# A change to a kernel

A Trainium2 kernel in Tile for eight cores. Each change is traced through the code before it is run; then its result is given, and at the end why.

## The reference

~~~python
import numpy as np
import jax
import jax.numpy as jnp
def _softmax(x, axis=-1):
    return jax.nn.softmax(x, axis=axis)
def _gelu(x):
    return jax.nn.gelu(x, approximate=True)
def _silu(x):
    return jax.nn.silu(x)
def _sigmoid(x):
    return jax.nn.sigmoid(x)
def _layernorm(x, axis=-1, eps=1e-05):
    m = jnp.mean(x, axis=axis, keepdims=True)
    v = jnp.var(x, axis=axis, keepdims=True)
    return (x - m) / jnp.sqrt(v + eps)
def _scatter_add(tgt, idx, src, axis=0):
    return tgt.at[idx].add(src)
def _segment_sum(src, seg, n):
    return jax.ops.segment_sum(src, seg, n)
kernel_name = 'mk_adj_resnorm_d1_adj_r2_bd391c'
def setup_float32(seed: int=0):
    np.random.seed(seed)
    _w = jnp.asarray
    def _rec_inputs():
        import jax
        import jax.numpy as jnp
        _gk = jax.random.key(0)
        x = -0.0004039 + 1 * jax.random.normal(jax.random.fold_in(_gk, 1), (64, 128, 384), jnp.float32)
        _w = (1.0 + jnp.arange(128, dtype=jnp.float32)) ** (-0.5)
        _w = _w / _w.mean()
        _pij = jnp.clip(0.125 * _w[:, None] * _w[None, :], 0.0, 1.0)
        _a = jax.random.uniform(jax.random.fold_in(_gk, 2), (64, 128, 128)) < _pij
        _af = _a.astype(jnp.float32)
        adj = _af
        return (x, adj)
    x, adj = _rec_inputs()
    def _L0_gnn_setup():
        import jax, jax.numpy as jnp
        import numpy as np
        B, S, H, L = (32, 256, 384, 2)
        def _layer_norm(z, a, b, eps=0.001):
            mu = jnp.mean(z, axis=-1, keepdims=True)
            sigma = jnp.std(z, axis=-1, keepdims=True, ddof=1)
            return (z - mu) / (sigma + eps) * a + b
        key = jax.random.key(0)
        ks = jax.random.split(key, 6)
        hidden_state = jax.random.normal(ks[0], (B, S, H), dtype=jnp.float32)
        adjacency_matrix = (jax.random.uniform(ks[1], (B, S, S)) < 0.2).astype(jnp.float32)
        W_left = 0.05 * jax.random.normal(ks[2], (L, H, H), dtype=jnp.float32)
        W_right = 0.05 * jax.random.normal(ks[3], (L, H, H), dtype=jnp.float32)
        W_lin = 0.05 * jax.random.normal(ks[4], (L, H, H), dtype=jnp.float32)
        b_lin = jnp.zeros((L, H), dtype=jnp.float32)
        ln_a = jnp.ones((L, H), dtype=jnp.float32)
        ln_b = jnp.zeros((L, H), dtype=jnp.float32)
        return {'hidden_state': hidden_state, 'adjacency_matrix': adjacency_matrix, 'W_left': W_left, 'W_right': W_right, 'W_lin': W_lin, 'b_lin': b_lin, 'ln_a': ln_a, 'ln_b': ln_b}
    _L0_gnn_all = _L0_gnn_setup()
    _L0_gnn_in = {k: v for k, v in _L0_gnn_all.items() if k in ('W_left', 'W_right', 'W_lin', 'b_lin', 'ln_a', 'ln_b')}
    del _L0_gnn_all
    return {'x': x, 'adj': adj, 'L0_gnn_W_left': _L0_gnn_in['W_left'], 'L0_gnn_W_right': _L0_gnn_in['W_right'], 'L0_gnn_W_lin': _L0_gnn_in['W_lin'], 'L0_gnn_b_lin': _L0_gnn_in['b_lin'], 'L0_gnn_ln_a': _L0_gnn_in['ln_a'], 'L0_gnn_ln_b': _L0_gnn_in['ln_b']}
def reference_float32(x, adj, L0_gnn_W_left, L0_gnn_W_right, L0_gnn_W_lin, L0_gnn_b_lin, L0_gnn_ln_a, L0_gnn_ln_b):
    import jax
    import jax.numpy as jnp
    def _L0_gnn_ref(hidden_state, adjacency_matrix, W_left, W_right, W_lin, b_lin, ln_a, ln_b):
        import jax, jax.numpy as jnp
        import numpy as np
        B, S, H, L = (32, 256, 384, 2)
        def _layer_norm(z, a, b, eps=0.001):
            mu = jnp.mean(z, axis=-1, keepdims=True)
            sigma = jnp.std(z, axis=-1, keepdims=True, ddof=1)
            return (z - mu) / (sigma + eps) * a + b
        temper = float(np.sqrt(H))
        adj = adjacency_matrix
        adj_tri = jnp.triu(adj, k=1)
        diag_mask = jnp.triu(adj, k=0) - adj_tri
        h = hidden_state
        for l in range(L):
            m_left = jnp.einsum('bsh,oh->bso', h, W_left[l])
            m_right = jnp.einsum('bsh,oh->bso', h, W_right[l])
            u_left = jnp.einsum('bih,bjh->bij', h, m_left) / temper
            u_right = jnp.einsum('bih,bjh->bij', h, m_right) / temper
            u = u_left * adj_tri + u_left * diag_mask + u_right * jnp.swapaxes(adj_tri, 1, 2)
            delta_exp_u = jnp.exp(u) * adj
            attention = delta_exp_u / (jnp.sum(delta_exp_u, axis=2, keepdims=True) + 1e-10)
            h_lin = jnp.einsum('bsh,oh->bso', h, W_lin[l]) + b_lin[l]
            ctx = jnp.matmul(attention, h_lin)
            h = jax.nn.relu(_layer_norm(ctx, ln_a[l], ln_b[l]))
        return h
    x = _layernorm(x + _L0_gnn_ref(x, adj, L0_gnn_W_left, L0_gnn_W_right, L0_gnn_W_lin, L0_gnn_b_lin, L0_gnn_ln_a, L0_gnn_ln_b), axis=-1)
    return x
_drawn_inputs = setup_float32
def setup_float32(seed=0):
    import zlib
    import numpy as np
    out = dict(_drawn_inputs(seed))
    spreads = {'L0_gnn_b_lin': (0.0, 0.1), 'L0_gnn_ln_a': (1.0, 0.2), 'L0_gnn_ln_b': (0.0, 0.1)}
    factors = {}
    for name, (base, spread) in spreads.items():
        noise = np.random.default_rng([zlib.crc32(name.encode()), seed]).standard_normal(out[name].shape)
        drawn = base * np.exp(spread * noise) if base else spread * noise
        out[name] = jnp.asarray(drawn.astype(out[name].dtype))
    for name, factor in factors.items():
        out[name] = (out[name] * factor).astype(out[name].dtype)
    return out
def setup_inputs():
    return {k: jnp.asarray(v).astype(jnp.bfloat16) for k, v in setup_float32(0).items()}
def reference(**inputs):
    out = reference_float32(**{k: v.astype(jnp.float32) for k, v in inputs.items()})
    return jax.tree.map(lambda v: v.astype(jnp.bfloat16), out)
~~~

## The kernel

This version passes the check below. Lines that stand in the diff are not repeated here, as marked.

~~~python
from concourse import bass, mybir
from concourse.libnrt import (
    PhysicalAddress,
    get_dma_mask_from_physical,
    logical_to_physical_core_id,
)
# ... lines 7 to 12 stand in the diff
S = 128
# ... lines 14 to 52 stand in the diff
        adjin = ins["adj"][:, :, :].rearrange("b s h -> s b h")
        nc.vector.memset(zeros[:], 0.0)
        nc.sync.dma_start(out=xt[0][:], in_=xin[:, 0:2, :])
        nc.scalar.dma_start(out=wl[0][:], in_=wview("L0_gnn_W_left", 0))
# ... lines 57 to 68 stand in the diff
        nc.sync.dma_start(out=wn[1][:], in_=wview("L0_gnn_W_lin", 1))
        nc.gpsimd.dma_start(out=blin[1][:], in_=ins["L0_gnn_b_lin"][1, :].partition_broadcast(S))
        nc.gpsimd.dma_start(out=ab1[:, 0, :], in_=ins["L0_gnn_ln_a"][1, :].partition_broadcast(S))
# ... lines 72 to 263 stand in the diff
                    if rank == 0:
                        inc = 0
                        for r in range(1, 8):
                            src = logical_to_physical_core_id(first + r, 0)
# ... lines 268 to 274 stand in the diff
                            )
# ... lines 276 to 296 stand in the diff
~~~

## The check

Each version is built for the chip and then run in the instruction-level simulator with its race detector on. The run must end, and the outputs must be finite and agree with the reference within bounds. A version can fail by a data race, a semaphore race, a deadlock, NaN or inf, wrong values, a read of memory that it has not written, or a refusal by the build. The simulator fills memory that was never written with NaN and refuses most reads of bytes that still belong to an earlier tile. Tile gives a tile its slot at its first write; tiles of one tag take their slots in the order in which the code first writes them, while other ready work may be reordered; a deadlock over slots is found when the kernel is built. The race detector takes semaphore waits and drains, with what follows from them, as order. Queue order serves between TensorE's matmuls and transposes, except in the row-tile case below; on another engine it does not order a compute instruction's write after an earlier compute instruction's read, whatever the distance. It also counts as data races, when nothing orders them, two engines on one PSUM bank and 32-partition quadrant, reads included; two matmuls from different row tiles of one tiling mode into one bank and quadrant; and two Pool instructions in which different Q7 cores both read or both write the same 16 partitions, the cores being counted from each operand's start partition. A wait on an engine's compute instruction covers its earlier compute instructions. Most reads of SBUF or PSUM bytes last written under another tensor's name are refused, padding included.

## Change 1, to the kernel above

~~~diff
--- before.py
+++ after.py
@@ -7,6 +7,7 @@
 from concourse.masks import make_identity
 AF = mybir.ActivationFunctionType
 OP = mybir.AluOpType
+ET = mybir.EngineType
 F32 = mybir.dt.float32
 BF = mybir.dt.bfloat16
 H = 384
@@ -14,39 +15,103 @@
 B = 8
 KC = 3
 NP = B // 2
+JOBS = ((0, 0), (0, 1), (0, 2), (1, 0), (0, 3), (1, 1), (1, 2), (1, 3))
+HOP = 0.2
 def input_shard_spec():
     cores = ("core_a", "core_b", "hbm")
     return {"x": (cores, None, None), "adj": (cores, None, None)}
+class Bank:
+    def __init__(self):
+        self.left = 0
+        self.slot = None
+        self.end = 0.0
+class Step:
+    def __init__(self, eng, cost, fn, deps, banks, prio, at):
+        self.eng, self.cost, self.fn = eng, cost, fn
+        self.deps, self.banks, self.prio, self.at = deps, banks, prio, at
+        self.end = None
+class Plan:
+    def __init__(self, banks):
+        self.steps = []
+        self.prio = 0
+        self.nbanks = banks
+    def add(self, eng, cost, fn, deps=(), banks=(), at=0.0):
+        s = Step(eng, cost, fn, [d for d in deps if d is not None], list(banks), (self.prio, len(self.steps)), at)
+        for b in s.banks:
+            b.left += 1
+        self.steps.append(s)
+        return s
+    def order(self):
+        free = {}
+        slots = [0.0] * self.nbanks
+        todo = list(self.steps)
+        done = []
+        while todo:
+            cand = {}
+            open_slots = [(t, i) for i, t in enumerate(slots) if t is not None]
+            for s in todo:
+                if any(d.end is None for d in s.deps):
+                    continue
+                est = max(free.get(s.eng, 0.0), s.at)
+                for d in s.deps:
+                    est = max(est, d.end + (0.05 if d.eng == s.eng else HOP))
+                need = [b for b in s.banks if b.slot is None]
+                if need:
+                    if not open_slots:
+                        continue
+                    est = max(est, min(open_slots)[0] + HOP)
+                cand.setdefault(s.eng, []).append((est, s))
+            best = None
+            for eng, lst in cand.items():
+                t0 = min(e for e, _ in lst)
+                e, s = min(((e, s) for e, s in lst if e <= t0 + 0.1), key=lambda v: v[1].prio)
+                if best is None or e < best[0]:
+                    best = (e, s)
+            e, s = best
+            for b in s.banks:
+                if b.slot is None:
+                    t, i = min((t, i) for i, t in enumerate(slots) if t is not None)
+                    b.slot = i
+                    slots[i] = None
+            s.end = e + s.cost
+            free[s.eng] = s.end
+            for b in s.banks:
+                b.left -= 1
+                b.end = max(b.end, s.end)
+                if b.left == 0:
+                    slots[b.slot] = b.end
+            todo.remove(s)
+            done.append(s)
+        return done
 def kernel(tc, ins, outs):
     nc = tc.nc
     out = outs[0]
     temper = float(H) ** 0.5
+    PE, ACT, DVE, POOL, SEND = "pe", "act", "dve", "pool", "send"
     with (
         tc.tile_pool(name="const", bufs=1) as const,
-        tc.tile_pool(name="work", bufs=2) as work,
-        tc.tile_pool(name="small", bufs=4) as small,
         tc.tile_pool(name="ps", bufs=1, space=bass.MemoryType.PSUM) as ps,
     ):
-        nc.scalar.preload_act_table_set("natural_log_exp_and_others")
-        recv = const.tile([S, 8, B, H], BF, name="recv")
-        xt = [const.tile([S, 2, H], BF, name=f"xt{g}") for g in range(NP)]
-        adj = const.tile([S, B, S], BF, name="adj")
-        adjT = [const.tile([S, 2, S], BF, name=f"adjT{g}") for g in range(NP)]
-        mlr = [const.tile([S, 2, 2, S], BF, name=f"mlr{g}") for g in range(NP)]
-        wl = [const.tile([S, KC, H], BF, name=f"wl{l}") for l in range(2)]
-        wr = [const.tile([S, KC, H], BF, name=f"wr{l}") for l in range(2)]
-        wn = [const.tile([S, KC, H], BF, name=f"wn{l}") for l in range(2)]
-        wT = [const.tile([S, KC, H], BF, name=f"wT{l}") for l in range(2)]
-        blin = [const.tile([S, H], BF, name=f"blin{l}") for l in range(2)]
-        ab1 = const.tile([S, 2, H], BF, name="ab1")
-        ab0 = const.tile([6, S], BF, name="ab0")
-        ab0T = const.tile([S, 6], F32, name="ab0T")
-        ident = const.tile([S, S], BF, name="ident")
-        zeros = const.tile([S, 4 * S], BF, name="zeros")
-        tiny = const.tile([S, 1], F32, name="tiny")
-        eps5 = const.tile([S, 1], F32, name="eps5")
-        def pst(shape, dt, tag, bufs):
-            return ps.tile(shape, dt, name=tag, tag=tag, bufs=bufs)
+        def sb(shape, dt, name):
+            return const.tile(shape, dt, name=name)
+        recv = sb([S, 8, B, H], BF, "recv")
+        xt = [sb([S, 2, H], BF, f"xt{g}") for g in range(NP)]
+        adj = [sb([S, 4, S], BF, f"adj{g}") for g in range(2)]
+        adjT = [sb([S, 2, S], BF, f"adjT{g}") for g in range(NP)]
+        mlr = [sb([S, 2, 2, S], BF, f"mlr{g}") for g in range(NP)]
+        wl = [sb([S, KC, H], BF, f"wl{l}") for l in range(2)]
+        wr = [sb([S, KC, H], BF, f"wr{l}") for l in range(2)]
+        wn = [sb([S, KC, H], BF, f"wn{l}") for l in range(2)]
+        wT = [sb([S, KC, H], BF, f"wT{l}") for l in range(2)]
+        blin = [sb([S, H], BF, f"blin{l}") for l in range(2)]
+        ab1 = sb([S, 2, H], BF, "ab1")
+        ab0 = sb([6, S], BF, "ab0")
+        ab0T = sb([S, 6], F32, "ab0T")
+        ident = sb([S, S], BF, "ident")
+        zeros = sb([S, 4 * S], BF, "zeros")
+        tiny = sb([S, 1], F32, "tiny")
+        eps5 = sb([S, 1], F32, "eps5")
+        bank = [ps.tile([S, 4 * S], F32, name=f"bank{i}", tag=f"bank{i}") for i in range(8)]
         def wview(name, l):
             return ins[name][l, :, :].rearrange("(k p) h -> p k h", p=S)
         xin = ins["x"][:, :, :].rearrange("b s h -> s b h")
@@ -57,12 +122,14 @@
         nc.sync.dma_start(out=wr[0][:], in_=wview("L0_gnn_W_right", 0))
         make_identity(nc, ident[:])
         nc.scalar.dma_start(out=wn[0][:], in_=wview("L0_gnn_W_lin", 0))
-        nc.sync.dma_start(out=adj[:], in_=adjin)
+        nc.sync.dma_start(out=xt[1][:], in_=xin[:, 2:4, :])
+        nc.sync.dma_start(out=adj[0][:], in_=adjin[:, 0:4, :])
         nc.gpsimd.dma_start(out=blin[0][:], in_=ins["L0_gnn_b_lin"][0, :].partition_broadcast(S))
-        nc.sync.dma_start(out=xt[1][:], in_=xin[:, 2:4, :])
+        nc.scalar.preload_act_table_set("natural_log_exp_and_others")
         nc.gpsimd.dma_start(out=ab0[0:3, :], in_=ins["L0_gnn_ln_a"][0, :].rearrange("(k p) -> k p", p=S))
         nc.gpsimd.dma_start(out=ab0[3:6, :], in_=ins["L0_gnn_ln_b"][0, :].rearrange("(k p) -> k p", p=S))
         nc.sync.dma_start(out=xt[2][:], in_=xin[:, 4:6, :])
+        nc.sync.dma_start(out=adj[1][:], in_=adjin[:, 4:8, :])
         nc.sync.dma_start(out=xt[3][:], in_=xin[:, 6:8, :])
         nc.sync.dma_start(out=wl[1][:], in_=wview("L0_gnn_W_left", 1))
         nc.sync.dma_start(out=wr[1][:], in_=wview("L0_gnn_W_right", 1))
@@ -72,192 +139,397 @@
         nc.gpsimd.dma_start(out=ab1[:, 1, :], in_=ins["L0_gnn_ln_b"][1, :].partition_broadcast(S))
         nc.gpsimd.memset(tiny[:], 1e-36)
         nc.gpsimd.memset(eps5[:], 1e-5)
-        warm = pst([S, 4 * S], F32, "q", 2)
-        for _ in range(8):
-            nc.tensor.matmul(out=warm[:], lhsT=zeros[:, 0:S], rhs=zeros[:], start=True, stop=True)
-        def small_t(w):
-            return small.tile([S, w], F32, name=f"s{w}", tag=f"s{w}", bufs=16)
-        def evac(eng, dst, src):
-            if eng is nc.scalar:
-                nc.scalar.copy(dst, src)
+        plan = Plan(8)
+        add = plan.add
+        def f32v(b, w):
+            return bank[b.slot][:, 0:w]
+        def bfv(b, w):
+            return bank[b.slot][:].bitcast(BF)[:, 0:w]
+        def load(at):
+            return add("dma", 0.0, lambda: None, at=at)
+        d_x = [load(t) for t in (3.2, 6.6, 8.6, 10.0)]
+        d_wl0, d_wr0, d_wn0 = load(4.1), load(5.0), load(6.0)
+        d_adj = [load(7.6), load(9.4)]
+        d_blin0, d_ab0 = load(7.8), load(8.2)
+        d_wl1, d_wr1, d_wn1 = load(11.0), load(12.0), load(13.0)
+        d_blin1, d_ab1 = load(12.0), load(12.5)
+        def warm():
+            b = Bank()
+            for _ in range(8):
+                add(
+                    PE,
+                    0.427,
+                    lambda: nc.tensor.matmul(
+                        out=f32v(b, 512), lhsT=zeros[:, 0:S], rhs=zeros[:], start=True, stop=True
+                    ),
+                    banks=[b],
+                )
+        def transpose_all(pairs):
+            for o, i in pairs:
+                nc.tensor.transpose(out=o, in_=i, identity=ident[:])
+        def copy(eng, o, i):
+            if eng == ACT:
+                nc.scalar.copy(o, i)
             else:
-                eng.tensor_copy(dst, src)
-        def prep_w(l):
+                nc.vector.tensor_copy(o, i)
+        s_wT = {}
+        def prep_w(l, dma, engs):
+            deps = []
             for c in range(KC):
-                pt = pst([S, H], BF, "tp", 1)
+                b = Bank()
+                p = add(
+                    PE,
+                    0.2,
+                    lambda b=b, c=c: transpose_all(
+                        [
+                            (bfv(b, H)[:, k * S : (k + 1) * S], wn[l][:, k, c * S : (c + 1) * S])
+                            for k in range(KC)
+                        ]
+                    ),
+                    deps=[dma],
+                    banks=[b],
+                )
+                deps.append(
+                    add(
+                        engs[c],
+                        0.27 if engs[c] == DVE else 0.4,
+                        lambda b=b, c=c: copy(engs[c], wT[l][:, c, :], bfv(b, H)),
+                        deps=[p],
+                        banks=[b],
+                    )
+                )
+            s_wT[l] = deps
+        s_ab0 = [None]
+        def prep_ab0():
+            b = Bank()
+            def tr():
+                nc.tensor.transpose(out=bfv(b, 6), in_=ab0[:], identity=ident[0:6, 0:6])
+            p = add(PE, 0.05, tr, deps=[d_ab0], banks=[b])
+            s_ab0[0] = add(DVE, 0.07, lambda: nc.vector.tensor_copy(ab0T[:], bfv(b, 6)), deps=[p], banks=[b])
+        s_adjT, s_mlr = {}, {}
+        def prep_adj(g):
+            b = Bank()
+            src = adj[g // 2]
+            o = 2 * (g % 2)
+            p = add(
+                PE,
+                0.14,
+                lambda: transpose_all([(bfv(b, 256)[:, i * S : (i + 1) * S], src[:, o + i, :]) for i in range(2)]),
+                deps=[d_adj[g // 2]],
+                banks=[b],
+            )
+            c = add(
+                DVE,
+                0.2,
+                lambda: nc.vector.tensor_copy(adjT[g][:], bfv(b, 256).rearrange("p (n s) -> p n s", s=S)),
+                deps=[p],
+                banks=[b],
+            )
+            def sel(dst, src_, cmp, fj, cm):
+                nc.gpsimd.affine_select(
+                    out=dst, in_=src_, pattern=[[0, 2], [fj, S]], compare_op=cmp, fill=0.0, base=0, channel_multiplier=cm
+                )
+            m1 = add(
+                POOL,
+                0.36,
+                lambda: sel(mlr[g][:, :, 1, :], src[:, o : o + 2, :], OP.is_gt, 1, -1),
+                deps=[d_adj[g // 2]],
+            )
+            m0 = add(POOL, 0.36, lambda: sel(mlr[g][:, :, 0, :], adjT[g][:], OP.is_ge, -1, 1), deps=[c])
+            s_adjT[g] = c
+            s_mlr[g] = [m0, m1]
+        def attention(l, g, hT, hdeps, wdeps):
+            tag = f"{l}{g}"
+            q = sb([S, KC, 2, 2, S], BF, "q" + tag)
+            hl = sb([S, 2, H + 1], BF, "hl" + tag)
+            t = sb([S, 2, 2, S], F32, "t" + tag)
+            u = sb([S, 2, S], F32, "u" + tag)
+            e = sb([S, 2, S], BF, "e" + tag)
+            em = sb([S, 2, S], BF, "em" + tag)
+            add(POOL, 0.05, lambda: nc.gpsimd.memset(hl[:, :, H : H + 1], 1.0))
+            def qmm(b, c, side):
+                w = (wl, wr)[side][l]
                 for k in range(KC):
-                    nc.tensor.transpose(
-                        out=pt[:, k * S : (k + 1) * S],
-                        in_=wn[l][:, k, c * S : (c + 1) * S],
-                        identity=ident[:],
-                    )
-                evac(nc.vector, wT[l][:, c, :], pt[:])
-        def prep_ab0():
-            pt = pst([S, 6], BF, "tp", 1)
-            nc.tensor.transpose(out=pt[:], in_=ab0[:], identity=ident[0:6, 0:6])
-            nc.vector.tensor_copy(ab0T[:], pt[:])
-        def prep_adj(g):
-            pt = pst([S, 2, S], BF, "tp", 1)
+                    nc.tensor.matmul(
+                        out=f32v(b, 512)[:, side * 256 : side * 256 + 256],
+                        lhsT=w[:, k, c * S : (c + 1) * S],
+                        rhs=hT[:, k, :, :],
+                        start=k == 0,
+                        stop=k == KC - 1,
+                    )
+            qs = []
+            for c in range(KC):
+                b = Bank()
+                p0 = add(PE, 0.394, lambda b=b, c=c: qmm(b, c, 0), deps=hdeps + [wdeps[0]], banks=[b])
+                p1 = add(PE, 0.394, lambda b=b, c=c: qmm(b, c, 1), deps=[p0, wdeps[1]], banks=[b])
+                qs.append(
+                    add(
+                        ACT,
+                        0.478,
+                        lambda b=b, c=c: nc.scalar.copy(q[:, c, :, :, :].rearrange("p a n s -> p (a n s)"), f32v(b, 512)),
+                        deps=[p1],
+                        banks=[b],
+                    )
+                )
+            def lin(b, i):
+                for k in range(KC):
+                    nc.tensor.matmul(
+                        out=f32v(b, H), lhsT=hT[:, k, i, :], rhs=wT[l][:, k, :], start=k == 0, stop=k == KC - 1
+                    )
+            hls = []
             for i in range(2):
-                nc.tensor.transpose(out=pt[:, i, :], in_=adj[:, 2 * g + i, :], identity=ident[:])
-            nc.vector.tensor_copy(adjT[g][:], pt[:])
-            nc.gpsimd.affine_select(
-                out=mlr[g][:, :, 0, :],
-                in_=adjT[g][:],
-                pattern=[[0, 2], [-1, S]],
-                compare_op=OP.is_ge,
-                fill=0.0,
-                base=0,
-                channel_multiplier=1,
-            )
-            nc.gpsimd.affine_select(
-                out=mlr[g][:, :, 1, :],
-                in_=adj[:, 2 * g : 2 * g + 2, :],
-                pattern=[[0, 2], [1, S]],
-                compare_op=OP.is_gt,
-                fill=0.0,
-                base=0,
-                channel_multiplier=-1,
-            )
-        def load_h(g):
-            hT = work.tile([S, KC, 2, S], BF, name="hT0", tag="hT0", bufs=2)
-            pt = pst([S, KC, 2, S], BF, "tp", 1)
-            for i in range(2):
-                for c in range(KC):
-                    nc.tensor.transpose(
-                        out=pt[:, c, i, :], in_=xt[g][:, i, c * S : (c + 1) * S], identity=ident[:]
-                    )
-            nc.scalar.copy(hT[:], pt[:])
-            return hT
-        def attention(l, hT, g):
-            q = work.tile([S, KC, 2, 2, S], BF, name="qsb", tag="qsb", bufs=2)
-            for c in range(KC):
-                pq = pst([S, 2, 2, S], F32, "q", 2)
-                for side, w in ((0, wl[l]), (1, wr[l])):
+                b = Bank()
+                p = add(PE, 0.59, lambda b=b, i=i: lin(b, i), deps=hdeps + s_wT[l], banks=[b])
+                hls.append(
+                    add(
+                        DVE,
+                        0.469,
+                        lambda b=b, i=i: nc.vector.tensor_tensor(
+                            out=hl[:, i, 0:H], in0=f32v(b, H), in1=blin[l][:], op=OP.add
+                        ),
+                        deps=[p, (d_blin0, d_blin1)[l]],
+                        banks=[b],
+                    )
+                )
+            b = Bank()
+            def score():
+                for i in range(2):
                     for k in range(KC):
                         nc.tensor.matmul(
-                            out=pq[:, side, :, :],
-                            lhsT=w[:, k, c * S : (c + 1) * S],
-                            rhs=hT[:, k, :, :],
+                            out=f32v(b, 512)[:, i * 256 : i * 256 + 256].rearrange("p (a s) -> p a s", s=S),
+                            lhsT=hT[:, k, i, :],
+                            rhs=q[:, k, :, i, :],
                             start=k == 0,
                             stop=k == KC - 1,
                         )
-                nc.scalar.copy(q[:, c, :, :, :], pq[:])
-            hls = []
+            p = add(PE, 0.79, score, deps=qs, banks=[b])
+            m = add(
+                DVE,
+                0.602,
+                lambda: nc.vector.tensor_tensor(
+                    out=t[:], in0=f32v(b, 512).rearrange("p (n a s) -> p n a s", a=2, s=S), in1=mlr[g][:], op=OP.mult
+                ),
+                deps=[p] + s_mlr[g],
+                banks=[b],
+            )
+            a = add(
+                DVE,
+                0.7,
+                lambda: nc.vector.tensor_tensor(out=u[:], in0=t[:, :, 0, :], in1=t[:, :, 1, :], op=OP.add),
+                deps=[m],
+            )
+            x = add(
+                ACT,
+                0.307,
+                lambda: nc.scalar.activation(out=e[:], in_=u[:], func=AF.Exp, scale=1.0 / temper),
+                deps=[a],
+            )
+            y = add(
+                POOL,
+                0.625,
+                lambda: nc.gpsimd.tensor_tensor(out=em[:], in0=e[:], in1=adjT[g][:], op=OP.mult),
+                deps=[x, s_adjT[g]],
+            )
+            stat = sb([S, 2, 2], F32, "stat" + tag)
+            es = sb([S, 2], F32, "es" + tag)
+            sg = sb([S, 2, 2], F32, "sg" + tag)
+            r = sb([S, 2], F32, "r" + tag)
+            nb = sb([S, 2], F32, "nb" + tag)
+            pcs, agg = [], []
             for i in range(2):
-                pl = pst([S, H], F32, "lin", 1)
-                for k in range(KC):
-                    nc.tensor.matmul(
-                        out=pl[:], lhsT=hT[:, k, i, :], rhs=wT[l][:, k, :], start=k == 0, stop=k == KC - 1
-                    )
-                hl = work.tile([S, H + 1], BF, name="hl", tag="hl", bufs=6)
-                nc.gpsimd.memset(hl[:, H : H + 1], 1.0)
-                nc.vector.tensor_tensor(out=hl[:, 0:H], in0=pl[:], in1=blin[l][:], op=OP.add)
-                hls.append(hl)
-            sc = pst([S, 2, 2, S], F32, "sc", 1)
+                b = Bank()
+                st = sb([S, 6], F32, f"st{tag}{i}")
+                p = add(
+                    PE,
+                    0.2,
+                    lambda b=b, i=i: nc.tensor.matmul(
+                        out=f32v(b, H + 1), lhsT=em[:, i, :], rhs=hl[:, i, :], start=True, stop=True
+                    ),
+                    deps=[y, hls[i]],
+                    banks=[b],
+                )
+                def stats(b=b, i=i, st=st):
+                    nc.vector.bn_stats(st[:], f32v(b, H))
+                    nc.vector.bn_aggr(stat[:, i, :], st[:])
+                    nc.vector.tensor_scalar(
+                        es[:, i : i + 1], f32v(b, H + 1)[:, H : H + 1], 1e-3, 1e-13, op0=OP.mult, op1=OP.add
+                    )
+                agg.append(add(DVE, 0.61, stats, deps=[p], banks=[b]))
+                pcs.append(b)
+            def lnexp():
+                nc.scalar.activation(
+                    out=sg[:, :, 0], in_=stat[:, :, 1], func=AF.Ln, scale=H / (H - 1.0), bias=tiny[:]
+                )
+                nc.scalar.activation(out=sg[:, :, 1], in_=sg[:, :, 0], func=AF.Exp, scale=0.5)
+            le = add(ACT, 0.4, lnexp, deps=agg)
+            def recip():
+                nc.vector.tensor_tensor(out=r[:], in0=sg[:, :, 1], in1=es[:], op=OP.add)
+                nc.vector.reciprocal(r[:], r[:])
+                nc.vector.scalar_tensor_tensor(
+                    out=nb[:], in0=stat[:, :, 0], scalar=-1.0, in1=r[:], op0=OP.mult, op1=OP.mult
+                )
+            rc = add(DVE, 0.25, recip, deps=[le])
+            return pcs, stat, r, nb, rc
+        def layer0(g):
+            hT = sb([S, KC, 2, S], BF, f"hTa{g}")
+            b = Bank()
+            p = add(
+                PE,
+                0.42,
+                lambda: transpose_all(
+                    [
+                        (bfv(b, 768)[:, (2 * c + i) * S : (2 * c + i + 1) * S], xt[g][:, i, c * S : (c + 1) * S])
+                        for i in range(2)
+                        for c in range(KC)
+                    ]
+                ),
+                deps=[d_x[g]],
+                banks=[b],
+            )
+            h = add(
+                DVE,
+                0.46,
+                lambda: nc.vector.tensor_copy(hT[:].rearrange("p k n s -> p (k n s)"), bfv(b, 768)),
+                deps=[p],
+                banks=[b],
+            )
+            pcs, stat, r, nb, rc = attention(0, g, hT, [h], [d_wl0, d_wr0])
+            t1 = sb([S, 2, H], BF, f"t1{g}")
+            ts = []
             for i in range(2):
-                for k in range(KC):
-                    nc.tensor.matmul(
-                        out=sc[:, i, :, :],
-                        lhsT=hT[:, k, i, :],
-                        rhs=q[:, k, :, i, :],
-                        start=k == 0,
-                        stop=k == KC - 1,
-                    )
-            t = work.tile([S, 2, 2, S], F32, name="t", tag="t", bufs=2)
-            nc.vector.tensor_tensor(out=t[:], in0=sc[:], in1=mlr[g][:], op=OP.mult)
-            u = work.tile([S, 2, S], F32, name="u", tag="u", bufs=2)
-            nc.vector.tensor_tensor(out=u[:], in0=t[:, :, 0, :], in1=t[:, :, 1, :], op=OP.add)
-            e = work.tile([S, 2, S], BF, name="e", tag="e", bufs=2)
-            nc.scalar.activation(out=e[:], in_=u[:], func=AF.Exp, scale=1.0 / temper)
-            em = work.tile([S, 2, S], BF, name="em", tag="em", bufs=3)
-            nc.gpsimd.tensor_tensor(out=em[:], in0=e[:], in1=adjT[g][:], op=OP.mult)
-            return em, hls
-        def context(em, hls):
-            stat = small.tile([S, 2, 2], F32, name="stat", tag="stat", bufs=6)
-            es = small_t(2)
-            pcs = []
+                ts.append(
+                    add(
+                        DVE,
+                        0.53,
+                        lambda i=i: nc.vector.tensor_scalar(
+                            t1[:, i, :],
+                            f32v(pcs[i], H),
+                            stat[:, i, 0:1],
+                            r[:, i : i + 1],
+                            op0=OP.subtract,
+                            op1=OP.mult,
+                        ),
+                        deps=[rc],
+                        banks=[pcs[i]],
+                    )
+                )
+            hT1 = sb([S, KC, 2, S], BF, f"hTb{g}")
+            b1 = Bank()
+            p = add(
+                PE,
+                0.42,
+                lambda: transpose_all(
+                    [
+                        (bfv(b1, 768)[:, (2 * c + i) * S : (2 * c + i + 1) * S], t1[:, i, c * S : (c + 1) * S])
+                        for i in range(2)
+                        for c in range(KC)
+                    ]
+                ),
+                deps=ts,
+                banks=[b1],
+            )
+            hs = []
+            for c in range(KC):
+                hs.append(
+                    add(
+                        ACT,
+                        0.451,
+                        lambda c=c: nc.scalar.activation(
+                            out=hT1[:, c, :, :].rearrange("p n s -> p (n s)"),
+                            in_=bfv(b1, 768)[:, c * 256 : c * 256 + 256],
+                            func=AF.Relu,
+                            scale=ab0T[:, c : c + 1],
+                            bias=ab0T[:, 3 + c : 4 + c],
+                        ),
+                        deps=[p, s_ab0[0]],
+                        banks=[b1],
+                    )
+                )
+            return hT1, hs
+        def layer1(g, hT, hdeps, send, tail):
+            pcs, stat, r, nb, rc = attention(1, g, hT, hdeps, [d_wl1, d_wr1])
+            ta = sb([S, 2, H], BF, f"ta{g}")
+            tb = sb([S, 2, H], BF, f"tb{g}")
+            tcc = sb([S, 2, H], BF, f"tc{g}")
+            y = sb([S, 2, H], F32, f"y{g}")
+            o = sb([S, 2, H], BF, f"o{g}")
+            fs = sb([S, 2, 2], F32, f"fs{g}")
+            fl = sb([S, 2, 2], F32, f"fl{g}")
+            fb = sb([S, 2], F32, f"fb{g}")
+            def bcast(k):
+                return ab1[:, k : k + 1, :].to_broadcast([S, 2, H])
+            norm = [
+                add(
+                    ACT,
+                    0.56,
+                    lambda i=i: nc.scalar.activation(
+                        out=ta[:, i, :], in_=f32v(pcs[i], H), func=AF.Identity, scale=r[:, i : i + 1], bias=nb[:, i : i + 1]
+                    ),
+                    deps=[rc],
+                    banks=[pcs[i]],
+                )
+                for i in range(2)
+            ]
+            aggs = []
             for i in range(2):
-                pc = pst([S, H + 1], F32, "ctx", 3)
-                nc.tensor.matmul(out=pc[:], lhsT=em[:, i, :], rhs=hls[i][:], start=True, stop=True)
-                st = small.tile([S, 6], F32, name="st6", tag="st6", bufs=8)
-                nc.vector.bn_stats(st[:], pc[:, 0:H])
-                nc.vector.bn_aggr(stat[:, i, :], st[:])
-                nc.vector.tensor_scalar(es[:, i : i + 1], pc[:, H : H + 1], 1e-3, 1e-13, op0=OP.mult, op1=OP.add)
-                pcs.append(pc)
-            a = small_t(2)
-            nc.scalar.activation(out=a[:], in_=stat[:, :, 1], func=AF.Ln, scale=H / (H - 1.0), bias=tiny[:])
-            s = small_t(2)
-            nc.scalar.activation(out=s[:], in_=a[:], func=AF.Exp, scale=0.5)
-            d = small_t(2)
-            nc.vector.tensor_tensor(out=d[:], in0=s[:], in1=es[:], op=OP.add)
-            r = small_t(2)
-            nc.vector.reciprocal(r[:], d[:])
-            return pcs, stat, r
-        def affine(eng, dst, src, mu, r):
-            if eng is nc.scalar:
-                nb = small_t(1)
-                nc.vector.scalar_tensor_tensor(out=nb[:], in0=mu, scalar=-1.0, in1=r, op0=OP.mult, op1=OP.mult)
-                nc.scalar.activation(out=dst, in_=src, func=AF.Identity, scale=r, bias=nb[:])
+                m = add(
+                    DVE,
+                    0.27,
+                    lambda i=i: nc.vector.tensor_tensor(out=tb[:, i, :], in0=ta[:, i, :], in1=ab1[:, 0, :], op=OP.mult),
+                    deps=[norm[i], d_ab1],
+                )
+                eng, obj, cost = (DVE, nc.vector, 0.27) if tail else (POOL, nc.gpsimd, 0.9)
+                a = add(
+                    eng,
+                    cost,
+                    lambda i=i, obj=obj: obj.tensor_tensor(out=tcc[:, i, :], in0=tb[:, i, :], in1=ab1[:, 1, :], op=OP.add),
+                    deps=[m],
+                )
+                def resid(i=i):
+                    nc.vector.scalar_tensor_tensor(
+                        out=y[:, i, :], in0=tcc[:, i, :], scalar=0.0, in1=xt[g][:, i, :], op0=OP.max, op1=OP.add
+                    )
+                    st = sb([S, 6], F32, f"fst{g}{i}")
+                    nc.vector.bn_stats(st[:], y[:, i, :])
+                    nc.vector.bn_aggr(fs[:, i, :], st[:])
+                aggs.append(add(DVE, 1.02, resid, deps=[a]))
+            def rstd(i, n):
+                nc.scalar.activation(out=fl[:, i : i + n, 0], in_=fs[:, i : i + n, 1], func=AF.Ln, bias=eps5[:])
+                nc.scalar.activation(out=fl[:, i : i + n, 1], in_=fl[:, i : i + n, 0], func=AF.Exp, scale=-0.5)
+            def nbias(i, n):
+                nc.vector.scalar_tensor_tensor(
+                    out=fb[:, i : i + n],
+                    in0=fs[:, i : i + n, 0],
+                    scalar=-1.0,
+                    in1=fl[:, i : i + n, 1],
+                    op0=OP.mult,
+                    op1=OP.mult,
+                )
+            def final_act(i):
+                nc.scalar.activation(
+                    out=o[:, i, :], in_=y[:, i, :], func=AF.Identity, scale=fl[:, i, 1:2], bias=fb[:, i : i + 1]
+                )
+            def final_dve(i):
+                nc.vector.tensor_scalar(
+                    o[:, i, :], y[:, i, :], fs[:, i, 0:1], fl[:, i, 1:2], op0=OP.subtract, op1=OP.mult
+                )
+            if tail:
+                for i in range(2):
+                    le = add(ACT, 0.4, lambda i=i: rstd(i, 1), deps=[aggs[i]])
+                    f = add(DVE, 0.39, lambda i=i: final_dve(i), deps=[le])
+                    add(SEND, 0.5, lambda i=i: send(2 * g + i, 1, o[:, i : i + 1, :]), deps=[f])
             else:
-                eng.tensor_scalar(dst, src, mu, r, op0=OP.subtract, op1=OP.mult)
-        def layer0(g):
-            hT = load_h(g)
-            em, hls = attention(0, hT, g)
-            pcs, stat, r = context(em, hls)
-            t1 = work.tile([S, 2, H], BF, name="t1", tag="t1", bufs=2)
-            for i in range(2):
-                affine((nc.vector, nc.scalar)[i], t1[:, i, :], pcs[i][:, 0:H], stat[:, i, 0:1], r[:, i : i + 1])
-            hT1 = work.tile([S, KC, 2, S], BF, name="hT1", tag="hT1", bufs=4)
-            pt = pst([S, KC, 2, S], BF, "tp", 1)
-            for c in range(KC):
-                for i in range(2):
-                    nc.tensor.transpose(
-                        out=pt[:, c, i, :], in_=t1[:, i, c * S : (c + 1) * S], identity=ident[:]
-                    )
-                nc.scalar.activation(
-                    out=hT1[:, c, :, :],
-                    in_=pt[:, c, :, :],
-                    func=AF.Relu,
-                    scale=ab0T[:, c : c + 1],
-                    bias=ab0T[:, 3 + c : 4 + c],
-                )
-            return hT1
-        def layer1(g, hT, send, tail):
-            em, hls = attention(1, hT, g)
-            pcs, stat, r = context(em, hls)
-            fst = small.tile([S, 2, 2], F32, name="stat", tag="stat", bufs=6)
-            o = work.tile([S, 2, H], BF, name="o", tag="o", bufs=4)
-            ys = []
-            for i in range(2):
-                t1 = work.tile([S, H], BF, name="t1b", tag="t1b", bufs=3)
-                nc.vector.scalar_tensor_tensor(
-                    out=t1[:], in0=pcs[i][:, 0:H], scalar=stat[:, i, 0:1], in1=ab1[:, 0, :], op0=OP.subtract, op1=OP.mult
-                )
-                t2 = work.tile([S, H], BF, name="t2", tag="t2", bufs=3)
-                nc.vector.scalar_tensor_tensor(
-                    out=t2[:], in0=t1[:], scalar=r[:, i : i + 1], in1=ab1[:, 1, :], op0=OP.mult, op1=OP.add
-                )
-                y = work.tile([S, H], F32, name="y", tag="y", bufs=4)
-                nc.vector.scalar_tensor_tensor(
-                    out=y[:], in0=t2[:], scalar=0.0, in1=xt[g][:, i, :], op0=OP.max, op1=OP.add
-                )
-                st = small.tile([S, 6], F32, name="st6", tag="st6", bufs=8)
-                nc.vector.bn_stats(st[:], y[:])
-                nc.vector.bn_aggr(fst[:, i, :], st[:])
-                ys.append(y)
-            a = small_t(2)
-            nc.scalar.activation(out=a[:], in_=fst[:, :, 1], func=AF.Ln, bias=eps5[:])
-            rstd = small_t(2)
-            nc.scalar.activation(out=rstd[:], in_=a[:], func=AF.Exp, scale=-0.5)
-            for i in range(2):
-                affine((nc.vector, nc.scalar)[i], o[:, i, :], ys[i][:], fst[:, i, 0:1], rstd[:, i : i + 1])
-            send(2 * g, 2, o)
+                le = add(ACT, 0.4, lambda: rstd(0, 2), deps=aggs)
+                f = add(DVE, 0.07, lambda: nbias(0, 2), deps=[le])
+                fin = [add(ACT, 0.6, lambda i=i: final_act(i), deps=[f]) for i in range(2)]
+                add(SEND, 0.5, lambda: send(2 * g, 2, o[:]), deps=fin)
         outv = out[:, :, :].rearrange("(r b) s h -> s r b h", b=B)
-        with tc.collective(replica_groups=[list(range(8))], shared_outs=[recv[:]], sems=NP) as cc:
+        nsem = NP + 1
+        with tc.collective(replica_groups=[list(range(8))], shared_outs=[recv[:]], sems=nsem) as cc:
+            sems = list(cc.sems)
             def send(b0, n, o):
-                sem = cc.sems[b0 // 2]
-                for arm in tc.SwitchCoreId([mybir.EngineType.Pool, mybir.EngineType.SP], n=128):
+                sem = sems.pop(0)
+                for arm in tc.SwitchCoreId([ET.Pool, ET.SP], n=128):
                     rank = arm.logical % 8
                     first = arm.logical - rank
                     root = PhysicalAddress.from_phys(logical_to_physical_core_id(first, 0), node_id=arm.pa.node_id)
@@ -268,7 +540,7 @@
                             inc += bin(get_dma_mask_from_physical(src, arm.pa.phys)).count("1")
                         cc.wait_entry_barrier(synchronizes=[recv[:]])
                         cc.wait_inc(sem, inc, acquire=[recv[:, :, b0 : b0 + n, :]])
-                        nc.sync.dma_start(out=outv[:, 0, b0 : b0 + n, :], in_=o[:])
+                        nc.sync.dma_start(out=outv[:, 0, b0 : b0 + n, :], in_=o)
                         for j in range(n):
                             nc.sync.dma_start(
                                 out=outv[:, 1:8, b0 + j, :], in_=recv[:, 1:8, b0 + j, :]
@@ -276,21 +548,28 @@
                     else:
                         cc.remote_dma(
                             recv[:, rank, b0 : b0 + n, :],
-                            o[:],
+                            o,
                             remote_sem=sem,
                             pid=root.pnc,
                             routing_id=root.rid,
                             dma_engine_mask=get_dma_mask_from_physical(arm.pa.phys, root.phys),
                         )
+            warm()
             h1 = {}
-            for l, g in ((0, 0), (0, 1), (1, 0), (0, 2), (0, 3), (1, 1), (1, 2), (1, 3)):
+            for n, (l, g) in enumerate(JOBS):
+                plan.prio = n
                 if l == 0:
+                    if g == 0:
+                        prep_w(0, d_wn0, [DVE] * 3)
+                        prep_ab0()
                     prep_adj(g)
-                    if g == 0:
-                        prep_w(0)
-                        prep_ab0()
                     h1[g] = layer0(g)
                 else:
                     if g == 0:
-                        prep_w(1)
-                    layer1(g, h1[g], send, g == NP - 1)
+                        prep_w(1, d_wn1, [DVE] * 3)
+                    layer1(g, *h1[g], send, n == len(JOBS) - 1)
+            steps = plan.order()
+            print({e: (round(max(s.end for s in steps if s.eng==e),1), round(sum(s.cost for s in steps if s.eng==e),1)) for e in ("pe","act","dve","pool","send")})
+            with tc.manual_schedule(engines={ET.PE, ET.Activation, ET.DVE, ET.Pool}):
+                for s in steps:
+                    s.fn()
~~~

### Trace

1. Hunks in order.
 - Header: adds `ET`, `JOBS`, `HOP`, and the classes `Bank`, `Step`, `Plan` (a host-side list scheduler with 8 slots).
 - Pools: `work` and `small` go. Every SBUF tile is now a `const` tile with a name. PSUM becomes eight tiles `bank0..bank7`, [128, 512] F32 each. `adj` splits into `adj[0]`, `adj[1]`.
 - Loads: order changes, one more `adj` DMA, and the activation table preload moves.
 - Body: each operation becomes a closure in `plan.add`, with a `Bank` whose `slot` is fixed later by `plan.order()`. Q, t, u, e, em, hl, stats and the layer tiles are allocated per (l, g).
 - Collective: `sems=NP` becomes `NP + 1`, `send` pops from a list and takes an AP `o`, and the tail sends one graph at a time.
 - End: `steps = plan.order()`, a print, then `s.fn()` under `tc.manual_schedule`.

2. PSUM space and views. Each bank is 512*4 = 2048 bytes, so 8 tiles fill the 16 KiB exactly. `bfv(b, 768)` is 1536 bytes of the 2048, and `f32v(b, H + 1)` is 1540 bytes. Transposes write 128 contiguous bf16 columns, or 6 for `ab0`, an even run at an aligned start, so no half-word is lost. PSUM closes.

3. Loads and names. `prep_adj(g)` reads `adj[g // 2]` at `o = 2 * (g % 2)`: g=0 takes adj[0][0:2], g=1 adj[0][2:4], g=2 adj[1][0:2], g=3 adj[1][2:4]. The loads are `adjin[:, 0:4, :]` and `adjin[:, 4:8, :]`, so the indices match. `zeros` has its memset, and `ident` comes from `make_identity` before any transpose. The `hl` ones column is set by `nc.gpsimd.memset(hl[:, :, H : H + 1], 1.0)`. That step is in no `deps` list, so does it precede the context matmul in program order? It has no dependency and costs 0.05 on Pool, so its estimate is as early as Pool is free, whereas `y` on the same engine waits for `x`. Within a job its priority also precedes `y`. It is emitted first; this closes.

4. Semaphores. Non-tail jobs g=0,1,2 of layer 1 send `send(2 * g, 2, o[:])`, which is 3 pops. The tail is (1, 3), n = 7, which sends twice with n=1. That totals 5 = `NP + 1`. All SEND steps share one "engine" in the plan, and every core runs the same host plan, so pop order is equal on all cores. `recv[:, rank, b0:b0+n, :]` regions are disjoint. The barrier call per send is as before. This closes.

5. Engine legality. Pool touches only SBUF: `affine_select` from `src`/`adjT`, `em`, `hl`, `tcc`. The `t` multiply reads one PSUM input and `mlr` from SBUF. `hl` adds PSUM to `blin`. The Trainium skill's PSUM page allows at most one PSUM tensor input per VectorE instruction, and each keeps to that; in `stats`, `es` reads PSUM only. ACT reads PSUM in `copy`, Relu and Identity. No illegal operand shows.

6. Closures over a name rebound later. In the loops the lambdas carry `b=b`. `score` does not: `b = Bank()` is followed by `def score():` using `f32v(b, 512)`, and the mask multiply is `lambda: ... in0=f32v(b, 512)`, also without a default. After them, in the same function, `for i in range(2): b = Bank()` rebinds `b`. All `fn` run after the plan is finished, so when score runs, `b` is the Bank of the second context matmul, `pcs[1]`. Both score and the multiply therefore use the slot of `pcs[1]`, not the one that the planner reserved.
 The pair agree with each other, so the scores themselves can survive. The question is whether that slot holds a live value at score time. Slots are taken by `min((t, i))`, the least recently freed. If few other allocations fall between score and context, the slot is still idle. If it was held (for instance by another job's q, lin or ctx bank) the score overwrites data not yet read. Between score and context lie the multiply 0.602, add 0.7, exp 0.307 and mask 0.625, over 2.2 µs, during which q and lin groups of other jobs take banks on eight slots. Over eight jobs a clobber is likely. Dependency tracking would order the accesses in the emitted order, so no race: the result would be wrong finite values. Not certain without running the planner by hand.

7. SBUF growth, in bytes per partition. Formerly `work` and `small` rotated; now every SBUF tile is in one `bufs=1` pool. Base tiles:
 - recv 8*8*384*2 = 49152; xt 4*1536 = 6144; adj 2*1024 = 2048; adjT 4*512 = 2048; mlr 4*1024 = 4096.
 - wl, wr, wn, wT: 8*2304 = 18432; blin 1536; ab1 1536; ab0 256; ident 256; zeros 1024.
 - ab0T 24, tiny 4, eps5 4.
 The sum is 86560.

8. Per `attention`, called 8 times: q 3*2*2*128*2 = 3072; hl 2*385*2 = 1540; t 2048; u 1024; e 512; em 512; stat 16, es 8, sg 16, r 8, nb 8; two st of 24. The sum is 8812, times 8 = 70496.
 Per `layer0`, 4 times: hTa, t1, hTb at 1536 = 4608, times 4 = 18432.
 Per `layer1`, 4 times: ta, tb, tc, o at 1536 = 6144; y 3072; fs 16, fl 16, fb 8; two fst of 24. The sum is 9304, times 4 = 37216.
 Total raw: 86560 + 70496 + 18432 + 37216 = 212704.

9. The limit. The Trainium skill's SBUF page gives 224 KiB active less 16 KiB of DMA descriptor scratch, about 208 KiB = 212992 bytes. Raw leaves 288 bytes. Tile pads each SBUF tile to 32 bytes per partition, however, so the small tiles grow:
 - Base: 24 to 32, 4 to 32 twice: +64, giving 86624.
 - Attention: hl 1540 to 1568 (+28); five small tiles 56 to 160 (+104); two st 48 to 64 (+16); sum 8960, times 8 = 71680.
 - layer1: 40 to 96 (+56), 48 to 64 (+16): 9376, times 4 = 37504.
 Padded total: 86624 + 71680 + 18432 + 37504 = 214240, which is 1248 bytes over 212992.

10. Could a released tile give its bytes to another? Each name is its own tag in a `bufs=1` pool, and slots are shared only inside one tag. The pool stays open to the end, and `recv` stays too. No sharing relieves the sum, it seems. Even unpadded, 288 bytes must cover anything else that the build reserves.

11. Weighing. The space overrun is met first, while the kernel is built, and does not depend on the schedule; its one uncertainty is the exact usable figure, which the skill gives as approximate. If the build fits after all, the rebound `b` in `score` puts the scores in a bank planned for someone else, and wrong values are the likely result. Forecast: the build refuses the kernel for lack of SBUF.

Verdict before the run: the build refuses it (chance of passing: 11 in 100).

### Result

The version gave wrong values.

~~~text
AssertionError: relative error 4.414847e-01 > 2e-2
assert 0.44148467233242916 < 0.02
~~~

## Trying a fix

Step 6 of the trace found this fault. The relative error 0.44148 against 2e-2 fits it: `score` and the mask multiply run with the last `b`, so the scores land in the slot of `pcs[1]`, which another group may still hold. Both closures must keep their own `Bank`.

~~~diff
--- before.py
+++ after.py
@@ -293,5 +293,5 @@
                 )
             b = Bank()
-            def score():
+            def score(b=b):
                 for i in range(2):
                     for k in range(KC):
@@ -307,5 +307,5 @@
                 DVE,
                 0.602,
-                lambda: nc.vector.tensor_tensor(
+                lambda b=b: nc.vector.tensor_tensor(
                     out=t[:], in0=f32v(b, 512).rearrange("p (n a s) -> p n a s", a=2, s=S), in1=mlr[g][:], op=OP.mult
                 ),
~~~

The defaults bind the score bank when each closure is made, so the write and the read use the slot that the planner reserved. The other closures over `b` either carry a default or sit where `b` is never rebound. No tile, bank or semaphore is added, and the plan itself is unchanged. What remains is a fault in ordering or in the sends that the wrong values hid, which looks unlikely. Chance of passing: 90 in 100.

The patched version passed the check.

The pass confirms step 6: with `b=b` on `score` and on the mask multiply, the values agree and no second fault shows. It does not show which access collided, and the patched version was not run on a chip. The patch cures the fault and adds no order. It takes back no part of the change; the other printed closures over `b` need no mending.

## Why change 1 failed

A Python closure looks its free name up when it is called, and here each `fn` is called only after `plan.order()`; the planner, for its part, protects only the `Bank` objects listed in `banks=`. The first is Python's own rule; the second is read in `Plan.order`. Before the change, `sc = pst([S, 2, 2, S], F32, "sc", 1)` gave the scores a tile of their own, and the matmuls were issued at once. With `bank[i]` one long-lived tile, Tile orders the accesses as emitted but cannot tell one group's data from another's. The wrong bank address is built into the program, so a chip would compute wrong values too (not run).

The trace in hindsight. Step 6 found the cause and then left it as "Not certain".

The verdict was turned by step 9, with its "1248 bytes over 212992". The build did not refuse, and the patched version, with the same tiles, passed. The Trainium skill's SBUF page gives the usable space as approximately 208 KiB; an overrun under 2 KiB against an approximate limit could not carry certainty, and step 11 put it first. The tile sizes were added correctly, so the error lies in step 10's claim that "No sharing relieves the sum": layer 0's `t1{g}` and layer 1's `t` both get the names `t10` to `t13`, so each pair shares one tag and one slot.

What could be read in the code beforehand: the contrast between `lambda b=b, c=c` elsewhere and the bare `b` here, with eight slots shared by eight interleaved jobs whose plan never reserves the slot for `pcs[1]` at score time. Step 6 itself weighed this over eight jobs and called a clobber likely, which should have led the forecast.

To carry over. When a change defers emission into closures run after planning, check every closure for names the enclosing function rebinds later, especially where neighbours use `b=b`. An SBUF sum within about a kilobyte or two of an approximate limit should not outrank such a definite fault.
